# A change to a kernel

A Trainium2 kernel in raw Bass. Each change is traced through the code before it is run; then its result is given, and at the end why.

## The inputs

The reference program's inputs, by name, type and shape:

~~~text
x: float32 [6250, 64]
src: int32 [200000]
dst: int32 [200000]
edge_attr_64: float32 [200000, 64]
L0_gnn_Wl1: float32 [64, 64]
L0_gnn_bl1: float32 [64]
L0_gnn_Wr1: float32 [64, 64]
L0_gnn_br1: float32 [64]
L0_gnn_We1: float32 [64, 64]
L0_gnn_att1: float32 [64]
L0_gnn_bo1: float32 [64]
L0_gnn_Wl2: float32 [64, 64]
L0_gnn_bl2: float32 [64]
L0_gnn_Wr2: float32 [64, 64]
L0_gnn_br2: float32 [64]
L0_gnn_We2: float32 [64, 64]
L0_gnn_att2: float32 [64]
L0_gnn_bo2: float32 [64]
L0_gnn_Wskip: float32 [64, 64]
L0_gnn_bskip: float32 [64]
L1_gnn_eps: float32 []
L1_gnn_W1: float32 [64, 64]
L1_gnn_b1: float32 [64]
L1_gnn_W2: float32 [64, 64]
L1_gnn_b2: float32 [64]
L1_gnn_gamma: float32 [64]
L1_gnn_beta: float32 [64]
L2_gnn_qk_w: float32 [64, 64]
L2_gnn_qk_b: float32 [64]
L2_gnn_v_w: float32 [64, 64]
L2_gnn_v_b: float32 [64]
L2_gnn_o_w: float32 [64, 64]
L2_gnn_o_b: float32 [64]
L2_gnn_ln_g: float32 [64]
L2_gnn_ln_b: float32 [64]
L3_gnn_W1: float32 [64, 128]
L3_gnn_b1: float32 [128]
L3_gnn_W2: float32 [128, 64]
L3_gnn_b2: float32 [64]
~~~

## The kernel

This version passes the check below. Parts that the changes do not touch are left out, as marked.

~~~python
import concourse.bass as bass
from concourse import mybir
from contextlib import ExitStack
import numpy as np
F32 = mybir.dt.float32
BF16 = mybir.dt.bfloat16
I32 = mybir.dt.int32
I16 = mybir.dt.int16
ALU = mybir.AluOpType
ACT = mybir.ActivationFunctionType
AX = mybir.AxisListType
P = 128
N = 6250
D = 64
E = 200000
NT = -(-N // P)
NP = NT * P
GE = 512
GC = GE // P
NG = -(-E // GE)
EP = NG * GE
NGC = -(-NG // P)
# ... lines 23 to 29 stand in the diff
VTAB = VCOLS * P
IDLE = HB - 1
NCH = EP // P
WD = 8
PACK = 1024
SLOTS = 3
SPARE = 2
NW = NP // WD
WT = P // WD
WOVEN = NW // 2 // RING
NWC = -(-NW // P)
NWP = NWC * P
NCC = -(-NCH // P)
CODE = 128
BIAS = 1 << 15
FREE = 16
ROW = D
XR = 3 * D
LOADS = 5
FAR = 1.0e30
CEIL = 1.0e29
EPS = 1.0e-5
class Kit:
    def __init__(self, nc, ctx):
        self.nc, self.ctx = nc, ctx
    def sb(self, name, shape, dt=F32, ctx=None):
        return (ctx or self.ctx).enter_context(self.nc.sbuf_tensor(name, shape, dt))
    def ps(self, name, shape, dt=F32, ctx=None):
        return (ctx or self.ctx).enter_context(self.nc.psum_tensor(name, shape, dt))
    def sem(self, name):
        self.sems.append(self.held.enter_context(self.nc.semaphore(name)))
        return self.sems[-1]
def phase(build_phase):
    def phased(nc, k, *args, **kw):
        k.held, k.sems = ExitStack(), []
        build_phase(nc, k, *args, **kw)
        with nc.Block() as block:
            @block.gpsimd
            def _(pool):
                for sem in k.sems:
                    pool.sem_clear(sem)
# ... lines 71 to 75 left out
def load_nodes(nc, k, x_d, x_sb, ident, identb, iota_node, ones):
    s_x, s_z, s_pool = k.sem("x_loaded"), k.sem("x_zeroed"), k.sem("const_made")
    full = N // P
    with nc.Block() as block:
# ... lines 80 to 90 left out
        def _(pool):
            pool.memset(ident[:], 0.0).then_inc(s_pool, 1)
            pool.wait_ge(s_pool, 1)
            pool.affine_select(out=ident[:], in_=ident[:], compare_op=ALU.not_equal, fill=1.0, base=0,
# ... lines 95 to 107 left out
def layer_norm(nc, k, tag, src, dst, tmp, st, relu_in=False, relu_out=False, add_to=None):
    s_var, s_sd = k.sem(tag + "_var"), k.sem(tag + "_sd")
    mean, var, sd, rs = (st[:, j, :] for j in range(4))
    with nc.Block() as block:
        @block.vector
        def _(dve):
# ... lines 114 to 118 left out
            dve.tensor_scalar(mean[:, 0:NT], mean[:, 0:NT], 1.0 / D, None, ALU.mult)
            dve.drain()
            dve.tensor_tensor(dst[:], src[:], per_node(mean), ALU.subtract)
            dve.drain()
            dve.tensor_tensor(tmp[:], dst[:], dst[:], ALU.mult)
# ... lines 124 to 126 left out
            dve.tensor_scalar(var[:, 0:NT], var[:, 0:NT], 1.0 / D, EPS, ALU.mult, ALU.add).then_inc(s_var, 1)
# ... lines 128 to 130 left out
            dve.tensor_tensor(dst[:], dst[:], per_node(rs), ALU.mult)
# ... lines 132 to 143 left out
def linear(nc, k, tag, h, w_d, width, out, ident):
    s_w, s_one = k.sem(tag + "_w"), k.sem(tag + "_one")
    s_stage, s_tr, s_ht, s_mm = (k.sem(tag + x) for x in ("_staged", "_turned", "_ht", "_mm"))
    s_out = k.sem(tag + "_out")
    with ExitStack() as own:
# ... lines 149 to 151 left out
        turned = k.ps(tag + "_tp", [P, 1024], F32, own)
# ... lines 153 to 158 left out
        def _(dve):
            dve.memset(ht[D:D + 1, :], 1.0).then_inc(s_one, 1)
            with dve.Fori(0, NT // TB) as i:
                dve.tensor_copy(stage[:], h[:, bass.ds(i * TB, TB), :]).then_inc(s_stage, 1)
                dve.wait_ge(s_mm, i + 1)
                dve.tensor_copy(out[:, bass.ds(i * TB, TB), 0:width],
                                made[:, 0:TB * P].rearrange("p (t f) -> p t f", f=P)[:, :, 0:width]).then_inc(s_out, 1)
        @block.tensor
        def _(pe):
            pe.wait_ge(s_w, 16)
            pe.wait_ge(s_one, 1)
            with pe.Fori(0, NT // TB) as i:
                pe.wait_ge(s_stage, i + 1)
                pe.nop(nofuse=True)
                for j in range(TB):
                    last = pe.transpose(turned[0:D, j * P:(j + 1) * P], stage[:, j, :], ident[:])
# ... lines 175 to 181 left out
        def _(act):
            with act.Fori(0, NT // TB) as i:
                act.wait_ge(s_tr, i + 1)
                act.activation(ht[0:D, :], turned[0:D, 0:TB * P], ACT.Copy).then_inc(s_ht, 1)
@phase
def visit_list(nc, k, dstr_d, dst16_d, code_d, turns_sb, scr_d, ident):
    s_in, s_pad, s_16, s_mm, s_rt, s_bc = (k.sem("vl_" + x) for x in ("in", "pad", "i16", "minmax", "round", "bcast"))
    s_code, s_tr, s_c, s_out, s_io = (k.sem("vl_" + x) for x in ("code", "turned", "codei", "stored", "iota"))
    full = NG // P
    with ExitStack() as own:
        sb = lambda n, s, d=F32: k.sb("vl_" + n, s, d, own)
        dst = sb("dst", [P, NGC, GE], I32)
        dst16 = sb("dst16", [P, NGC, GE], I16)
# ... lines 195 to 204 left out
        step = sb("step", [P, NGP])
# ... lines 206 to 217 left out
        def _(sp):
            sp.wait_ge(s_pad, 1)
            rows = dstr_d.rearrange("(g e) -> g e", e=GE)
# ... lines 221 to 223 left out
            rows16 = dst16_d.rearrange("(g e) -> g e", e=GE)
# ... lines 225 to 241 left out
        def _(dve):
# ... lines 243 to 258 left out
            dve.tensor_tensor(whole[:, 1, :], whole[:, 1, :], whole[:, 0, :], ALU.subtract)
            dve.tensor_tensor(fits[:], lohi[:, 1, :], lohi[:, 0, :], ALU.subtract)
            dve.tensor_scalar(whole[:, 0, :], whole[:, 0, :], 2.0, None, ALU.mult)
# ... lines 262 to 266 left out
            dve.tensor_tensor(lohi[:, 0, :], lohi[:, 0, :], fits[:], ALU.mult)
            dve.tensor_tensor(whole[:], whole[:], parted[:].unsqueeze(1).to_broadcast([P, 2, NGC]), ALU.mult)
# ... lines 269 to 278 left out
            dve.tensor_tensor(starts[:], ends[:], table[:, 1, :], ALU.subtract)
            dve.drain()
            dve.scalar_tensor_tensor(base[:], starts[:], 2.0, table[:, 0, :], ALU.mult, ALU.subtract)
            dve.drain()
            dve.tensor_tensor(step[:, 1:NGP], base[:, 1:NGP], base[:, 0:NGP - 1], ALU.subtract)
            dve.tensor_copy(step[:, 0:1], base[:, 0:1])
            dve.tensor_scalar(turns_f[:, 0:1], ends[:, NGP - 1:NGP], float(DRAIN + RING - 1), None, ALU.add)
            dve.tensor_scalar(turns_f[:, 1:2], ends[:, NGP - 1:NGP], float(DRAIN + RING - 1 + P), None, ALU.add)
# ... lines 287 to 289 left out
            dve.tensor_scalar(turns_sb[:], cols_i[:, 0:1], RING.bit_length() - 1, None, ALU.arith_shift_right)
# ... lines 291 to 293 left out
            cols = dve.value_load(cols_i[0:1, 1:2], min_val=1, max_val=VCOLS)
            with dve.Fori(0, cols) as j:
                dve.tensor_scalar(junk[:], ends[:], rank[:, bass.ds(j, 1)], 0.0, ALU.is_le, ALU.add,
                                  accum_out=grp[:, bass.ds(j, 1)])
                dve.drain()
                dve.scalar_tensor_tensor(junk[:], starts[:], rank[:, bass.ds(j, 1)], step[:], ALU.is_le, ALU.mult,
                                         accum_out=off[:, bass.ds(j, 1)])
                dve.drain()
            dve.tensor_scalar(ok[:], rank[:], ends[:, NGP - 1:NGP], None, ALU.is_lt)
            dve.scalar_tensor_tensor(off[:], rank[:], 2.0, off[:], ALU.mult, ALU.subtract)
# ... lines 304 to 306 left out
            dve.scalar_tensor_tensor(grp[:], grp[:], float(CODE), off[:], ALU.mult, ALU.add)
            dve.drain()
            dve.tensor_tensor(grp[:], grp[:], ok[:], ALU.mult)
# ... lines 310 to 321 left out
def split3(dve, src, parts, rest):
    dve.tensor_copy(parts(0), src)
    dve.drain()
    dve.tensor_tensor(rest, src, parts(0), ALU.subtract)
# ... lines 326 to 328 left out
    dve.tensor_tensor(rest, rest, parts(1), ALU.subtract)
# ... lines 330 to 332 left out
class Counting:
    def __init__(self, k, ctx):
        sb = lambda n, s, d=F32: k.sb("adj_" + n, s, d, ctx)
# ... lines 336 to 343 left out
        self.tiles = sb("tiles", [P, 2, NT, WT, WD], BF16)
@phase
def adjacency_plan(nc, k, dstr_d, srcc_d, dstc_d, mm_d, wt_d, plan):
    s_in, s_mm, s_rt, s_bc, s_win, s_wt, s_tab = (k.sem("adj_" + x) for x in
                                                  ("in", "mm", "round", "bcast", "win", "wt", "tab"))
    s_cols, s_iota, s_set = k.sem("adj_cols"), k.sem("adj_iota"), k.sem("adj_set")
# ... lines 350 to 352 left out
    with ExitStack() as prep:
# ... lines 354 to 400 left out
        def _(dve):
# ... lines 402 to 417 left out
            dve.scalar_tensor_tensor(key[:, 0:NCH], key[:, 0:NCH], float(NT), part[:], ALU.mult, ALU.add)
            dve.wait_ge(s_iota, 1)
            dve.tensor_scalar(down[:], up[:], -1.0, BIG + 1.0, ALU.mult, ALU.add)
# ... lines 421 to 423 left out
            for a in range(NWC):
                dve.tensor_scalar(junk[:], ranges[:, 1, 0:NCH], wlo[:, a:a + 1], None, ALU.is_ge)
                dve.drain()
                dve.scalar_tensor_tensor(cond[:], ranges[:, 0, 0:NCH], whi[:, a:a + 1], junk[:], ALU.is_le, ALU.mult)
                dve.drain()
                dve.tensor_tensor_reduce(junk[:], cond[:], down[:], 1.0, 0.0, ALU.mult, ALU.max, accum_out=first[:, a:a + 1])
                dve.drain()
                dve.tensor_tensor_reduce(junk[:], cond[:], up[:], 1.0, 0.0, ALU.mult, ALU.max, accum_out=last[:, a:a + 1])
                dve.drain()
            dve.tensor_scalar(first[:], first[:], -1.0, BIG, ALU.mult, ALU.add)
# ... lines 434 to 439 left out
            dve.tensor_tensor(last[:], last[:], first[:], ALU.subtract)
# ... lines 441 to 447 left out
            dve.scalar_tensor_tensor(first[:], first[:], float(PACK), last[:], ALU.mult, ALU.add)
# ... lines 449 to 452 left out
def gat_tables(nc, k, tag, xlr, rows_d, xr_d):
    s_row, s_xr, s_out = k.sem(tag + "_rows"), k.sem(tag + "_xr"), k.sem(tag + "_rows_out")
# ... lines 455 to 458 left out
        none = k.sb(tag + "_none", [HALF, XR], BF16, own)
        block = own.enter_context(nc.Block())
        @block.vector
        def _(dve):
            dve.memset(none[:], 0.0)
            dve.tensor_copy(rows[:], xlr[:, :, 0:D])
            dve.drain().then_inc(s_row, 1)
            split3(dve, xlr[:, :, D:2 * D], lambda j: xr3[:, :, j, :], rest[:])
            dve.drain().then_inc(s_xr, 1)
        @block.sync
        def _(sp):
            sp.wait_ge(s_row, 1)
            sp.dma_start(rows_d.rearrange("(t p) f -> p t f", p=P), rows[:]).then_inc(s_out, 16)
            sp.dma_start(xr_d[HB:HB + 1, :, :].rearrange("b p f -> (b p) f"), none[:]).then_inc(s_out, 16)
            sp.wait_ge(s_xr, 1)
            for j in range(2):
                sp.dma_start(xr_d[0:HB, :, :].rearrange("(t b) p f -> b p t f", b=2)[j],
                             xr3[HALF * j:HALF * (j + 1), :, :, :].rearrange("p t q f -> p t (q f)")).then_inc(s_out, 16)
            sp.wait_ge(s_out, 64)
@phase
def gat_edges(nc, k, tag, ea_d, src_d, dst16_d, code_d, rows_d, xr_d, we_d, att_d, acc, top, ident,
# ... lines 480 to 487 stand in the diff
    s_used = [k.sem(f"{tag}_used_{x}") for x in ("first", "even", "odd")]
    s_window, s_empty, s_stored = (k.sem(f"{tag}_{x}") for x in ("window", "emptied", "stored"))
    w_first = second * (NW // 2)
    s_set, s_tab, s_w = k.sem(tag + "_set"), k.sem(tag + "_tab"), k.sem(tag + "_wts")
    def count(name, step, visit_delay):
        return step - visit_delay + delay[name] + 1 + FREE
    def window_chunks(eng, regs, w):
        eng.reg_load(regs[1], plan.wtab[0:1, bass.ds(w, 1)])
        eng.reg_alu(regs[0], regs[1], PACK.bit_length() - 1, ALU.logical_shift_right)
        eng.reg_alu(regs[1], regs[1], PACK - 1, ALU.bitwise_and)
        return eng.snap(regs[1], min_val=1, max_val=NCH // 2)
    with ExitStack() as own:
        sb = lambda n, sh, d=F32: k.sb(f"{tag}_{n}", sh, d, own)
        codes = sb("codes", [1, VTAB], I16)
        idx = sb("idx", [P, RING, GC], I32)
# ... lines 503 to 518 stand in the diff
        none = sb("none", [P, WD * NT], BF16)
        att = sb("att", [P, 2, P])
        mps = [k.ps(f"{tag}_mps{j}", [P, 512], F32, own) for j in range(2)]
        sps = [k.ps(f"{tag}_sps{j}", [P, 512], F32, own) for j in range(2)]
        tps = k.ps(f"{tag}_tps", [P, 512], F32, own)
        aps = k.ps(f"{tag}_aps", [P, 512], F32, own)
        counts = [k.ps(f"{tag}_counts{j}", [P, 512], F32, own) for j in range(2)]
        block = own.enter_context(nc.Block())
        @block.sync
        def _(sp):
            sp.dma_start(codes[:], code_d.rearrange("(a b) -> a b", a=1)).then_inc(s_tab, 16)
            sp.dma_start(we[:], we_d).then_inc(s_w, 16)
            sp.dma_start(att[:], att_d).then_inc(s_w, 16)
            sp.wait_ge(s_tab, 16)
            sp.wait_ge(s_set, 3)
            group = sp.alloc_register(tag + "_group")
            pair = sp.alloc_register(tag + "_sp_pair")
            half = [sp.alloc_register(f"{tag}_half{j}") for j in range(2)]
            turns = sp.value_load(turns_sb[0:1, 0:1], min_val=1, max_val=VTAB // RING)
            with sp.Fori(0, turns) as i:
                for u in range(RING):
                    step = i * RING + u
                    if u % 2 == 0:
                        sp.reg_load(pair, words[0:1, bass.ds(i * (RING // 2) + u // 2, 1)])
                    sp.reg_alu(group, pair, CODE.bit_length() - 1 + 16 * (u % 2), ALU.logical_shift_right)
                    sp.reg_add(group, group, BIAS // CODE)
                    sp.reg_alu(group, group, 2 * BIAS // CODE - 1, ALU.bitwise_and)
                    g = sp.snap(group, min_val=0, max_val=NG - 1)
                    sp.reg_alu(half[1], pair, 16 * (u % 2), ALU.logical_shift_right)
                    sp.reg_alu(half[1], half[1], CODE - 1, ALU.bitwise_and)
                    sp.reg_add(half[0], half[1], 1)
                    sp.reg_alu(half[0], half[0], CODE - 2, ALU.bitwise_and)
# ... lines 551 to 557 stand in the diff
                    for j in range(2):
                        sp.dma_start(xr[HALF * j:HALF * (j + 1), u, :],
                                     xr_d[bass.ds(blocks[j], 1), :, :]).then_inc(s_ld[u], 16)
        @block.gpsimd
        def _(pool):
            turns = pool.value_load(turns_sb[0:1, 0:1], min_val=1, max_val=VTAB // RING)
            pool.wait_ge(s_set, 3)
# ... lines 565 to 570 stand in the diff
                                                bass.IndirectOffsetOnAxis(ap=idx[:, u, c:c + 1], axis=0)
                                                ).then_inc(s_g[u], 16)
        @block.vector
        def _(dve):
            dve.memset(rows[:], 1.0)
            dve.memset(hit[:], 0.0)
            dve.memset(none[:], 0.0)
            dve.memset(xr[:], 0.0)
            dve.memset(miss[:], FAR)
            dve.memset(relu[:], 0.0)
            dve.memset(ea[:], 0.0)
            dve.memset(masked[:], FAR)
# ... lines 583 to 593 stand in the diff
            for n in ("masked", "relu", "top", "acc"):
                dve.sem_inc(s[n], FREE)
            dve.wait_ge(s_set, 3)
# ... lines 597 to 603 stand in the diff
            pair_turn, here = dve.alloc_register(tag + "_dve_pairs"), dve.alloc_register(tag + "_dve_chunk")
            span = [here, dve.alloc_register(tag + "_dve_span")]
            dve.reg_mov(pair_turn, 1)
            def hot(slot, w):
                c = dve.snap(here, min_val=0, max_val=NCH + SPARE - 1)
                dve.tensor_scalar(plan.hot_lo[:, slot, :], plan.iota_lo[:], plan.low[:, bass.ds(c, 1)], None, ALU.is_equal)
                dve.tensor_scalar(plan.hot_key[:, slot, :], plan.iota_key[:], plan.winbase[:, bass.ds(w, 1)],
                                  plan.key[:, bass.ds(c, 1)], ALU.add, ALU.is_equal).then_inc(s_hot[slot], 1)
            def count_edges(step):
                w = step + w_first
                pairs = window_chunks(dve, span, w)
                dve.wait_ge(s_used[0], step + 1)
                hot(0, w)
                with dve.Fori(0, pairs):
                    turn = dve.snap(pair_turn, min_val=1, max_val=1 << 24)
                    for b in range(2):
                        dve.reg_add(here, here, 1)
                        dve.wait_ge(s_used[1 + b], turn)
                        hot(1 + b, w)
# ... lines 623 to 676 stand in the diff
            for n in ("fifth", "weight", "evac"):
                act.sem_inc(s[n], FREE)
            act.sem_inc(s_set, 1)
            act.wait_ge(s_set, 3)
            turns = act.value_load(turns_sb[0:1, 0:1], min_val=1, max_val=VTAB // RING)
# ... lines 682 to 701 stand in the diff
                to = plan.tiles[:, bass.ds(slot, 1), :, part, :]
                act.activation(to.rearrange("p a h d -> p (a h) d"),
                               counts[u % 2][:, 0:WD * NT].rearrange("p (d h) -> p h d", h=NT), ACT.Copy).then_inc(s_empty, 1)
            def store(step, turn, to, what):
                act.wait_ge(s_empty, step + 3)
                act.wait_ge(s_stored, turn)
                act.dma_start(to, what).then_inc(s_stored, 16)
            half = NT // 2
            def half_tile(first_step, slot):
                a = WT // 2 * second
                for u in range(RING):
                    visit(first_step + u, u)
                    empty(first_step + u, u, slot, a + u)
                with nc.allow_non_contiguous_dma(reason="half a tile, once"):
                    store(first_step + RING - 1, (half * (1 - second)) * 16 + 16,
                          adj_d[half, :, :].rearrange("p (h w d) -> p h (w d)", w=WT, d=WD)[:, :, a * WD:(a + WT // 2) * WD],
                          plan.tiles[:, slot, :, a:a + WT // 2, :].rearrange("p h w d -> p h (w d)"))
            if second:
                half_tile(0, 1)
            with act.Fori(0, half) as i:
                slot = act.snap(i & 1, min_val=0, max_val=1)
                for u in range(2 * RING):
                    step = i * (2 * RING) + (u + RING * second)
                    visit(step, u)
                    empty(step, u, slot, u)
                store(step, (i + second) * 16 + 16,
                      adj_d[bass.ds(i + (half + 1) * second, 1), :, :].rearrange("a p f -> (a p) f"),
                      plan.tiles[:, bass.ds(slot, 1), :, :, :].rearrange("p a h w d -> p (a h w d)"))
            if not second:
                half_tile(half * 2 * RING, 0)
            with act.Fori(WOVEN, turns) as i:
                for u in range(RING):
                    visit(i * RING + u, u)
            act.wait_ge(s_stored, (half + 1) * 16 + 16)
        @block.tensor
        def _(pe):
            pe.wait_ge(s_w, 32)
            for n in ("message", "score", "turned", "sum"):
                pe.sem_inc(s[n], FREE)
            pe.sem_inc(s_set, 1)
            pe.wait_ge(s_set, 3)
            turns = pe.value_load(turns_sb[0:1, 0:1], min_val=1, max_val=VTAB // RING)
            for sem in s_used:
                pe.sem_inc(sem, 1)
            pair_turn = pe.alloc_register(tag + "_pe_pairs")
            span = [pe.alloc_register(f"{tag}_pe_span{j}") for j in range(2)]
            pe.reg_mov(pair_turn, 1)
            def count_edges(step, bank):
                def add(slot, start):
                    return pe.matmul(bank[:, 0:WD * NT], plan.hot_lo[:, slot, :], plan.hot_key[:, slot, :], start=start,
                                     stop=False)
                pairs = window_chunks(pe, span, step + w_first)
                pe.wait_ge(s_empty, step + 1)
                pe.wait_ge(s_hot[0], step + 1)
                add(0, True).then_inc(s_used[0], 1)
                with pe.Fori(0, pairs):
                    turn = pe.snap(pair_turn, min_val=1, max_val=1 << 24)
                    for b in range(2):
                        pe.wait_ge(s_hot[1 + b], turn)
                        add(1 + b, False).then_inc(s_used[1 + b], 1)
                    pe.reg_add(pair_turn, pair_turn, 1)
                pe.matmul(bank[:, 0:WD * NT], none[:, 0:P], none[:], start=False, stop=True).then_inc(s_window, 1)
# ... lines 764 to 799 stand in the diff
                    last.then_inc(s["sum"], 1)
            with pe.Fori(0, WOVEN) as i:
                turn(i, True)
            with pe.Fori(WOVEN, turns) as i:
                turn(i, False)
@phase
def gat_merge(nc, k, tag, acc, top):
    s_diff, s_exp = k.sem(tag + "_merge_diff"), k.sem(tag + "_merge_exp")
    with ExitStack() as own:
        odd = k.sb(tag + "_odd_top", [P, NT], F32, own)
        both = k.sb(tag + "_both_top", [P, NT], F32, own)
        fall = k.sb(tag + "_merge_fall", [P, 2, NT], F32, own)
        wide = acc[:].rearrange("p (t b) f -> p t b f", b=2)
        tops = top[:].rearrange("p (t b) -> p t b", b=2)
        scale = lambda p, j, a: fall[p, j, a:NT].unsqueeze(2).to_broadcast([p.stop - p.start, NT - a, D + 1])
        low, high, every = slice(0, HALF), slice(HALF, P), slice(0, P)
        block = own.enter_context(nc.Block())
        @block.vector
        def _(dve):
            dve.memset(odd[:], CEIL)
            dve.drain()
# ... lines 821 to 825 left out
            dve.tensor_tensor(fall[:, 0, :], both[:], tops[:, :, 0], ALU.subtract)
            dve.tensor_tensor(fall[:, 1, :], both[:], odd[:], ALU.subtract)
            dve.drain().then_inc(s_diff, 1)
            dve.wait_ge(s_exp, 1)
            dve.tensor_tensor(wide[:, :, 0, :], wide[:, :, 0, :], scale(every, 0, 0), ALU.mult)
            dve.tensor_tensor(wide[low, 0:NT - 1, 1, :], wide[low, 0:NT - 1, 1, :], scale(low, 1, 1), ALU.mult)
            dve.tensor_tensor(wide[high, :, 1, :], wide[high, :, 1, :], scale(high, 1, 0), ALU.mult)
# ... lines 833 to 836 left out
        def _(act):
            act.wait_ge(s_diff, 1)
            act.activation(fall[:], fall[:], ACT.Exp).then_inc(s_exp, 1)
def gat_mean(nc, k, acc, out, bias_sb, st, add=None):
    with nc.Block() as block:
        @block.vector
        def _(dve):
            whole = acc[:].rearrange("p (t b) f -> p t b f", b=2)[:, :, 0, :]
# ... lines 845 to 848 left out
            dve.tensor_tensor(out[:], whole[:, :, 0:D], per_node(st[:, 1, :]), ALU.mult)
# ... lines 850 to 855 left out
def propagate(nc, k, tag, adj_d, parts, out, deg):
    PIECE = 7
    NPC = NT // PIECE
    s_in = [k.sem(f"{tag}_in{j}") for j in range(NPC)]
    s_mm, s_st, s_out, s_use = (k.sem(tag + x) for x in ("_mm", "_staged", "_out", "_used"))
    W = 3 * D + 1
    with ExitStack() as own:
# ... lines 863 to 868 left out
        def _(sp):
            with sp.Fori(0, NT) as t:
                for c in range(NPC):
                    sp.wait_ge(s_use, t * NPC + (c + 1))
                    sp.dma_start(adj[:, c, :], adj_d[bass.ds(t, 1), :, c * PIECE * P:(c + 1) * PIECE * P]).then_inc(s_in[c], 16)
        @block.tensor
        def _(pe):
            pe.sem_inc(s_use, NPC)
# ... lines 877 to 885 left out
            with pe.Fori(0, NT // 2) as i:
# ... lines 887 to 890 left out
        def _(act):
            act.sem_inc(s_st, 2)
            def tile(t, b):
                act.wait_ge(s_use, t * NPC + 2 * NPC)
                act.wait_ge(s_out, t + 1)
                act.activation(stage[:, b, :], banks[b][:, 0:W], ACT.Copy).then_inc(s_st, 1)
            with act.Fori(0, NT // 2) as i:
# ... lines 898 to 901 left out
        def _(dve):
            dve.sem_inc(s_out, 2)
            def tile(t, b):
                dve.wait_ge(s_st, t + 3)
                dve.tensor_tensor(tmp[:, b, :], stage[:, b, D:2 * D], stage[:, b, 2 * D:3 * D], ALU.add)
                if deg is not None:
                    dve.tensor_copy(deg[:, bass.ds(t, 1)], stage[:, b, 3 * D:W])
                dve.drain()
                dve.tensor_tensor(out[:, bass.ds(t, 1), :].rearrange("p a f -> p (a f)"), stage[:, b, 0:D],
                                  tmp[:, b, :], ALU.add).then_inc(s_out, 1)
            with dve.Fori(0, NT // 2) as i:
# ... lines 913 to 915 left out
def to_parts(nc, k, tag, src, parts, scale=None):
    with ExitStack() as own:
# ... lines 918 to 920 left out
        def _(dve):
            if scale is not None:
                dve.tensor_tensor(src[:], src[:], per_node(scale), ALU.mult)
# ... lines 924 to 927 left out
def mlp(nc, k, tag, h, wa_d, hid, wb_d, bias_row, out, ident):
    s_w, s_one, s_stage, s_tr, s_ht, s_m1, s_h2, s_mm = (k.sem(tag + x) for x in (
# ... lines 930 to 933 left out
    with ExitStack() as own:
# ... lines 935 to 939 left out
        turned = k.ps(tag + "_tp", [P, 1024], F32, own)
# ... lines 941 to 948 left out
        def _(dve):
# ... lines 950 to 953 left out
            with dve.Fori(0, NT // TB) as i:
                dve.tensor_copy(stage[:], h[:, bass.ds(i * TB, TB), :]).then_inc(s_stage, 1)
                dve.wait_ge(s_mm, i + 1)
                dve.nop(nofuse=True)
                dve.tensor_copy(out[:, bass.ds(i * TB, TB), 0:D],
# ... lines 959 to 961 left out
        def _(pe):
            pe.wait_ge(s_w, 32)
            pe.wait_ge(s_one, 1)
            with pe.Fori(0, NT // TB) as i:
                pe.wait_ge(s_stage, i + 1)
                pe.nop(nofuse=True)
                for j in range(TB):
                    last = pe.transpose(turned[0:D, j * P:(j + 1) * P], stage[:, j, :], ident[:])
# ... lines 970 to 979 left out
        def _(act):
            with act.Fori(0, NT // TB) as i:
                act.wait_ge(s_tr, i + 1)
                act.activation(ht[0:D, :], turned[0:D, 0:nodes], ACT.Copy).then_inc(s_ht, 1)
# ... lines 984 to 986 left out
def batch_norm(nc, k, z, h, x, ones, gb_d):
    s_g, s_sq, s_mm, s_var, s_sd, s_row, s_bp = (k.sem("bn_" + n) for n in
                                                 ("gb", "sq", "sums", "var", "sd", "row", "bcast"))
    lastp = N - (NT - 1) * P
    with ExitStack() as own:
        sb = lambda n, s: k.sb("bn_" + n, s, F32, own)
# ... lines 993 to 996 left out
        row = sb("row", [1, 2, D])
# ... lines 998 to 1003 left out
        def _(sp):
            sp.dma_start(gb[:], gb_d.rearrange("(o a) b -> o a b", o=1)).then_inc(s_g, 16)
        @block.vector
        def _(dve):
            dve.memset(sums[:], 0.0)
            dve.tensor_tensor(sq[:], z[:], z[:], ALU.mult)
# ... lines 1010 to 1015 left out
            dve.tensor_scalar(bc[:, 0, :], tot[:, 0:D], 1.0 / N, None, ALU.mult)
            dve.drain()
            dve.tensor_tensor(z[:], z[:], wide(bc[:, 0, :]), ALU.subtract)
            dve.drain()
            dve.tensor_tensor(sq[:], z[:], z[:], ALU.mult)
# ... lines 1021 to 1026 left out
            dve.tensor_scalar(st[:, 0, :], tot[0:1, 64:64 + D], 1.0 / N, EPS, ALU.mult, ALU.add).then_inc(s_var, 1)
            dve.wait_ge(s_sd, 1)
            dve.reciprocal(st[:, 2, :], st[:, 1, :])
            dve.wait_ge(s_g, 16)
            dve.drain()
            dve.tensor_tensor(row[:, 0, :], st[:, 2, :], gb[:, 0, :], ALU.mult)
# ... lines 1033 to 1037 left out
            dve.tensor_tensor(z[:], z[:], wide(bc[:, 0, :]), ALU.mult)
# ... lines 1039 to 1056 left out
def attention(nc, k, adj_d, qkv, out, identb):
# ... lines 1058 to 1065 left out
    s_set, s_tr, s_qt = k.sem("at_set"), k.sem("at_turned"), k.sem("at_qt")
    s_in = [k.sem(f"at_in{j}") for j in range(2)]
    s_q, s_s, s_e, s_w, s_sum, s_out = (k.sem("at_" + n) for n in ("query", "score", "exp", "weight", "sum", "out"))
    with ExitStack() as own:
# ... lines 1070 to 1072 left out
        with ExitStack() as prep:
            split = k.sb("at_split", [P, NT, 3, D], BF16, prep)
            stage = k.sb("at_stage", [P, 5, P], BF16, prep)
            turned = k.ps("at_turned", [P, 5, P], BF16, prep)
            block = prep.enter_context(nc.Block())
            @block.vector
            def _(dve):
# ... lines 1080 to 1085 left out
                with dve.Fori(0, NT) as t:
                    dve.tensor_copy(halves[:, 0:3, :], split[:, bass.ds(t, 1), :, :].rearrange("p t c f -> p (t c) f"))
# ... lines 1088 to 1093 left out
                    dve.nop(nofuse=True)
                    dve.tensor_copy(src[:, :, bass.ds(t, 1), :].rearrange("p a t n -> p a (t n)"), turned[:, 0:2, :])
                    dve.tensor_copy(ask[:, bass.ds(t, 1), :, :].rearrange("p t c n -> p (t c) n"), turned[:, 2:5, :])
                    dve.drain()
            @block.tensor
            def _(pe):
                with pe.Fori(0, NT) as t:
                    pe.wait_ge(s_set, t + 1)
                    pe.nop(nofuse=True)
                    for j in range(5):
                        last = pe.transpose(turned[:, j, :], stage[:, j, :], identb[:])
# ... lines 1105 to 1110 left out
        sps = [k.ps(f"at_s{j}", [P, 512], F32, own) for j in range(4)]
# ... lines 1112 to 1114 left out
        def _(sp):
            def tile(t, n, b):
                sp.wait_ge(s_out, t + 1)
                sp.dma_start(adj[:, b, :], adj_d[bass.ds(t, 1), :, :].rearrange("a p f -> (a p) f")).then_inc(s_in[b], 16)
            with sp.Fori(0, NT // 2) as i:
# ... lines 1120 to 1123 left out
        def _(pe):
            pe.sem_inc(s_sum, FREE)
            def tile(t, b):
# ... lines 1127 to 1135 left out
                for j, (a, z) in enumerate(quads):
                    pe.wait_ge(s_e, t * NQD + (back(j) + 1 + FREE))
                    for c in range(a, z):
                        to = sps[j % 4][:, (c - a) * P:(c - a + 1) * P]
# ... lines 1140 to 1147 left out
            with pe.Fori(0, NT // 2) as i:
# ... lines 1149 to 1152 left out
        def _(act):
            act.sem_inc(s_e, FREE)
            def tile(t, b):
                for j, (a, z) in enumerate(quads):
                    act.wait_ge(s_s, t * NQD + (j + 1))
                    act.wait_ge(s_w, t * NQD + (back(j) + 1 + FREE))
                    act.activation(ex[:, j % 4, 0:(z - a) * P], sps[j % 4][:, 0:(z - a) * P], ACT.Exp,
                                   scale=1.0 / 8.0).then_inc(s_e, 1)
            with act.Fori(0, NT // 2) as i:
# ... lines 1162 to 1165 left out
        def _(dve):
            dve.sem_inc(s_w, FREE)
            dve.sem_inc(s_out, 2)
            dve.tensor_copy(query[:, 0, :, :], ask[:, 0, :, :]).then_inc(s_q, 1)
            def tile(t, n, b, more):
                if more:
                    dve.tensor_copy(query[:, 1 - b, :, :], ask[:, bass.ds(t + 1, 1), :, :].rearrange("p a c n -> p (a c) n")).then_inc(s_q, 1)
                dve.wait_ge(s_in[b], n * 16 + 16)
                for j, (a, z) in enumerate(quads):
# ... lines 1175 to 1180 left out
                    dve.tensor_tensor(wt[:, j % 4, 0:w], e, adj[:, b, a * P:z * P], ALU.mult).then_inc(s_w, 1)
# ... lines 1182 to 1186 left out
                dve.tensor_scalar(out[:, bass.ds(t, 1), :].rearrange("p a f -> p (a f)"), ops[b][:, 0:D], den[:, 1:2],
                                  None, ALU.mult).then_inc(s_out, 1)
            with dve.Fori(0, NT // 2) as i:
# ... lines 1190 to 1192 left out
def add_wide(nc, k, x, y, scale=None, shift=None, relu=False):
    with nc.Block() as block:
        @block.vector
        def _(dve):
            if scale is not None:
                dve.tensor_tensor(y[:], y[:], scale[:].unsqueeze(1).to_broadcast([P, NT, D]), ALU.mult)
# ... lines 1199 to 1202 left out
def gin_input(nc, k, z, h, eps_sb):
    with nc.Block() as block:
        @block.vector
        def _(dve):
            dve.tensor_scalar(eps_sb[:], eps_sb[:], 1.0, None, ALU.add)
            dve.drain()
            dve.scalar_tensor_tensor(z[:], h[:], eps_sb[:, 0:1], z[:], ALU.mult, ALU.add)
@phase
def degree_scale(nc, k, deg, dinv):
    s_d, s_r = k.sem("deg_plus"), k.sem("deg_root")
# ... lines 1213 to 1222 left out
def gcn_output(nc, k, z, y, dinv, bias=None, x=None):
    with nc.Block() as block:
        @block.vector
        def _(dve):
            dve.tensor_tensor(z[:], z[:], y[:], ALU.add)
            dve.drain()
            dve.tensor_tensor(z[:], z[:], per_node(dinv), ALU.mult)
            if bias is not None:
                dve.drain()
                dve.tensor_tensor(z[:], z[:], bias[:].unsqueeze(1).to_broadcast([P, NT, D]), ALU.add)
# ... lines 1233 to 1235 left out
def build(nc, ins, out_d, stage):
    ctx = ExitStack()
    with ctx:
# ... lines 1239 to 1248 left out
        node = lambda n, c, w=D, d=F32: k.sb(n, [P, NT, w], d, c)
        x = node("x_sb", ctx)
        h = node("h_sb", ctx)
# ... lines 1252 to 1255 left out
        turns = k.sb("turns", [P, 1], I32)
# ... lines 1257 to 1261 left out
        visit_list(nc, k, ins["dst_row"], dst16_d, code_d, turns, scr_d, ident)
        def norm(tag, src, dst, **kw):
            with ExitStack() as own:
                layer_norm(nc, k, tag, src, dst, node(tag + "_tmp", own), stats, **kw)
        norm("ln0", x, h, relu_out=True)
        with ExitStack() as lay:
            plan = Counting(k, lay)
            adjacency_plan(nc, k, ins["dst_row"], ins["src_c"], ins["dst_c"], mm_d, wt_d, plan)
            g = node("g_sb", lay)
            for n in (1, 2):
                tag = f"gat{n}"
                with ExitStack() as edges:
                    with ExitStack() as own:
                        xlr = node(tag + "_xlr", own, 2 * D)
                        linear(nc, k, tag + "_lin", h if n == 1 else g, ins[f"wlr{n}"], 2 * D, xlr, ident)
                        gat_tables(nc, k, tag + "_tab", xlr, rows_d, xr_d)
                    acc = k.sb(tag + "_acc", [P, HB, D + 1], F32, edges)
                    top = k.sb(tag + "_top", [P, HB], F32, edges)
                    gat_edges(nc, k, tag, ins["ea"], ins["src_g"], dst16_d.rearrange("(g e) -> g e", e=GE), code_d,
                              rows_d, xr_d, ins[f"we{n}"], ins[f"att{n}"], acc, top, ident, iota_node, turns, plan, adj_d, n - 1)
                    gat_merge(nc, k, tag, acc, top)
                    if n == 1:
                        gat_mean(nc, k, acc, g, vec["bo1"], stats)
                    else:
                        with ExitStack() as own:
                            skip = node("skip", own)
                            linear(nc, k, "skip", h, ins["wskip"], D, skip, ident)
                            gat_mean(nc, k, acc, g, vec["bo2"], stats, skip)
# ... lines 1290 to 1298 left out
        parts = node("parts", ctx, 3 * D + 1, BF16)
        z = node("z_sb", ctx)
# ... lines 1301 to 1310 left out
        with ExitStack() as own:
            qkv = node("qkv", own, 2 * D)
# ... lines 1313 to 1322 left out
        to_parts(nc, k, "gcn1", h, parts, scale=dinv)
# ... lines 1324 to 1326 left out
        to_parts(nc, k, "gcn2", h, parts, scale=dinv)
# ... lines 1328 to 1336 left out
def load_vectors(nc, k, ins, vec, eps_sb):
    s = k.sem("vectors_in")
# ... lines 1339 to 1346 left out
def store_nodes(nc, k, x, out_d):
    s = k.sem("stored")
# ... lines 1349 to 1355 left out
def lay_out(i):
# ... lines 1357 to 1362 left out
    o["src_g"] = src.reshape(NG, GC, P).transpose(0, 2, 1)
    o["src_c"] = src.reshape(EP // P, P).T
    o["dst_c"] = dst.reshape(EP // P, P).T
    o["ea"] = ea.reshape(NG, 2, GE // 2, D).transpose(0, 1, 3, 2).reshape(NG, P, GE // 2)
# ... lines 1367 to 1404 left out
~~~

## The check

Each version is built for the chip and then run in the instruction-level simulator with its race detector on. The run must end, and the outputs must be finite and agree with the reference within bounds. A version can fail by a data race, a semaphore race, a deadlock, NaN or inf, wrong values, a read of memory that it has not written, or a refusal by the build. The simulator fills memory that was never written with NaN and refuses most reads of bytes that still belong to an earlier tile.

## Change 1, to the kernel above

~~~diff
--- before.py
+++ after.py
@@ -23,7 +23,8 @@
 NGP = NGC * P
 TB = 7
 RING = 8
-DRAIN = 5
+DRAIN = 4
+TURN = 4
 HB = 2 * NT
 HALF = P // 2
 VCOLS = -(-(NG * NT + 2 * RING + DRAIN) // P)
@@ -480,8 +481,9 @@
               iota_node, turns_sb, plan, adj_d, second):
     names = ("masked", "message", "fifth", "relu", "score", "top", "weight", "turned", "evac", "sum", "acc")
     s = {n: k.sem(f"{tag}_{n}") for n in names}
-    delay = {"masked": 0, "message": 1, "fifth": 1, "relu": 1, "score": 2, "top": 2, "weight": 2, "turned": 3,
-             "evac": 3, "sum": 4, "acc": 5}
+    delay = {"masked": 0, "message": 0, "fifth": 0, "relu": 1, "score": 1, "top": 2, "weight": 2, "turned": 2, "evac": 2,
+             "sum": 3, "acc": 4}
+    s_loaded = k.sem(tag + "_loaded")
     s_ld = [k.sem(f"{tag}_in{j}") for j in range(RING)]
     s_g = [k.ctx.enter_context(nc.semaphore(f"{tag}_rows{j}")) for j in range(RING)]
     s_hot = [k.sem(f"{tag}_hot_{x}") for x in ("first", "even", "odd")]
@@ -503,16 +505,15 @@
         rows = sb("rows", [P, RING, GC, D + 1])
         dstb = sb("dstb", [P, RING, GE], I16)
         ea = sb("ea", [P, RING, GE // 2])
-        hit = sb("hit", [P, 2, GE], BF16)
+        hit = sb("hit", [P, 4, GE], BF16)
         miss = sb("miss", [P, 4, GE], BF16)
         xr = sb("xr", [P, RING, XR], BF16)
         relu = sb("relu", [P, 2, GE // 2])
         masked = sb("masked", [P, 2, GE])
         wts = sb("weights", [P, 2, GE])
         wtsT = sb("weightsT", [P, 2, GE])
-        gmax = sb("gmax", [P, 2])
         newtop = sb("newtop", [P, 2])
-        fall = sb("fall", [P, 2])
+        oldtop = sb("oldtop", [P, 4])
         shrink = sb("shrink", [P, 4])
         words = codes[:].bitcast(I32)
         we = sb("we", [P, P])
@@ -551,7 +552,7 @@
                     sp.reg_alu(half[1], half[1], CODE - 2, ALU.bitwise_and)
                     sp.reg_add(half[1], half[1], 1)
                     blocks = [sp.snap(half[0], min_val=0, max_val=HB), sp.snap(half[1], min_val=1, max_val=HB - 1)]
-                    sp.wait_ge(s["sum"], count("sum", step, RING))
+                    sp.wait_ge(s["message"], count("message", step, RING))
                     sp.dma_start(idx[:, u, :], src_d[bass.ds(g, 1), :, :]).then_inc(s_ld[u], 16)
                     sp.dma_start(dstb[:, u, :], dst16_d[bass.ds(g, 1), :].to_broadcast([P, GE])).then_inc(s_ld[u], 16)
                     sp.dma_start(ea[:, u, :], ea_d[bass.ds(g, 1), :, :]).then_inc(s_ld[u], 16)
@@ -565,6 +566,8 @@
             with pool.Fori(0, turns) as i:
                 for u in range(RING):
                     pool.wait_ge(s_ld[u], i * (16 * LOADS) + 16 * LOADS)
+                    pool.sem_inc(s_loaded, 1)
+                    pool.wait_ge(s["sum"], count("sum", i * RING + u, RING))
                     pool.nop(nofuse=True)
                     for c in range(GC):
                         pool.indirect_dma_start(rows[:, u, c, 0:ROW], None, rows_d,
@@ -583,11 +586,13 @@
             dve.memset(wts[:], 0.0)
             dve.memset(wtsT[:], 0.0)
             dve.memset(newtop[:], 0.0)
-            dve.memset(fall[:], 0.0)
+            dve.memset(oldtop[:], 0.0)
             dve.memset(shrink[:], 0.0)
             dve.memset(acc[:], 0.0)
             dve.memset(top[:], CEIL)
             dve.memset(aps[:, 0:D + 1], 0.0)
+            dve.memset(mps[1][:, 0:GE // 2], 0.0)
+            dve.memset(sps[0][:], 0.0)
             dve.wait_ge(s_w, 32)
             dve.tensor_scalar(att[:], att[:], -1.0, None, ALU.mult)
             dve.drain().then_inc(s_set, 1)
@@ -597,7 +602,7 @@
             dve.wait_ge(s_tab, 16)
             turns = dve.value_load(turns_sb[0:1, 0:1], min_val=1, max_val=VTAB // RING)
             carry = [dve.alloc_register(f"{tag}_t{j}") for j in range(DRAIN)]
-            fresh = [dve.alloc_register(f"{tag}_f{j}") for j in range(RING)]
+            fresh = [dve.alloc_register(f"{tag}_f{j}") for j in range(TURN)]
             pair = dve.alloc_register(tag + "_dve_pair")
             for r in carry:
                 dve.reg_mov(r, IDLE)
@@ -623,54 +628,48 @@
                     dve.reg_add(pair_turn, pair_turn, 1)
             def turn(i, woven):
                 tiles = [dve.snap(r, min_val=0, max_val=IDLE) for r in carry]
-                for u in range(RING):
-                    step = i * RING + u
+                for u in range(TURN):
+                    step = i * TURN + u
                     if u % 2 == 0:
-                        dve.reg_load(pair, words[0:1, bass.ds(i * (RING // 2) + u // 2, 1)])
+                        dve.reg_load(pair, words[0:1, bass.ds(i * (TURN // 2) + u // 2, 1)])
                     else:
                         dve.reg_alu(pair, pair, 16, ALU.logical_shift_right)
                     dve.reg_alu(fresh[u], pair, CODE - 1, ALU.bitwise_and)
                     tiles.append(dve.snap(fresh[u], min_val=0, max_val=IDLE))
                     t = tiles[-1]
-                    tm, ta = tiles[-3], tiles[-6]
+                    tm, ta = tiles[-3], tiles[-5]
                     node = iota_node[:, bass.ds(t, 1)]
-                    dve.wait_ge(s_ld[u], i * (16 * LOADS) + 16 * LOADS)
-                    dve.wait_ge(s_g[u], i * (16 * GC) + 16 * GC)
-                    dve.wait_ge(s["message"], count("message", step, 2))
-                    dve.wait_ge(s["score"], count("score", step, 4))
+                    near = dstb[:, bass.ds((i & 1) * TURN + u, 1), :].rearrange("p a e -> p (a e)")
+                    dve.drain()
+                    dve.tensor_copy(oldtop[:, (u - 2) % 4:(u - 2) % 4 + 1], top[:, bass.ds(tm, 1)])
+                    dve.wait_ge(s_loaded, step + 1)
+                    dve.wait_ge(s["message"], count("message", step, 4))
                     dve.nop(nofuse=True)
-                    dve.tensor_scalar(hit[:, u % 2, :], dstb[:, u, :], node, None, ALU.is_equal)
-                    dve.tensor_scalar(miss[:, u % 4, :], dstb[:, u, :], node, FAR, ALU.not_equal, ALU.mult
+                    dve.tensor_scalar(hit[:, u % 4, :], near, node, None, ALU.is_equal)
+                    dve.tensor_scalar(miss[:, u % 4, :], near, node, FAR, ALU.not_equal, ALU.mult
                                       ).then_inc(s["masked"], 1)
-                    dve.wait_ge(s["sum"], count("sum", step, 5))
-                    a = acc[:, bass.ds(ta, 1), :].rearrange("p a f -> p (a f)")
-                    dve.scalar_tensor_tensor(a, a, shrink[:, (u - 5) % 4:(u - 5) % 4 + 1],
-                                             aps[:, 0:D + 1], ALU.mult, ALU.add).then_inc(s["acc"], 1)
-                    if woven:
-                        count_edges(step)
-                    dve.wait_ge(s["message"], count("message", step, 1))
                     dve.wait_ge(s["fifth"], count("fifth", step, 1))
-                    dve.nop(nofuse=True)
                     j = (u - 1) % 2
                     dve.tensor_tensor(relu[:, j, :], mps[j][:, 0:GE // 2], relu[:, j, :], ALU.max).then_inc(s["relu"], 1)
                     dve.wait_ge(s["score"], count("score", step, 2))
                     dve.wait_ge(s["weight"], count("weight", step, 4))
                     dve.nop(nofuse=True)
-                    j = (u - 2) % 2
-                    dve.tensor_tensor_reduce(masked[:, j, :], sps[j][:], miss[:, (u - 2) % 4, :], 1.0, CEIL,
-                                             ALU.add, ALU.min, accum_out=gmax[:, j:j + 1])
-                    dve.drain()
-                    dve.tensor_tensor(newtop[:, j:j + 1], top[:, bass.ds(tm, 1)], gmax[:, j:j + 1], ALU.min)
-                    dve.drain()
-                    dve.tensor_tensor(fall[:, j:j + 1], newtop[:, j:j + 1], top[:, bass.ds(tm, 1)], ALU.subtract
-                                      ).then_inc(s["top"], 1)
+                    j, o = (u - 2) % 2, (u - 2) % 4
+                    dve.tensor_tensor_reduce(masked[:, j, :], sps[j][:], miss[:, o, :], 1.0, oldtop[:, o:o + 1],
+                                             ALU.add, ALU.min, accum_out=newtop[:, j:j + 1]).then_inc(s["top"], 1)
+                    dve.wait_ge(s["sum"], count("sum", step, 4))
+                    a = acc[:, bass.ds(ta, 1), :].rearrange("p a f -> p (a f)")
+                    dve.scalar_tensor_tensor(a, a, shrink[:, u % 4:u % 4 + 1],
+                                             aps[:, 0:D + 1], ALU.mult, ALU.add).then_inc(s["acc"], 1)
                     dve.drain()
                     dve.tensor_copy(top[:, bass.ds(tm, 1)], newtop[:, j:j + 1])
+                    if woven:
+                        count_edges(step)
                 for r, t in zip(carry, tiles[-DRAIN:]):
                     dve.reg_mov(r, t)
-            with dve.Fori(0, WOVEN) as i:
+            with dve.Fori(0, WOVEN * RING // TURN) as i:
                 turn(i, True)
-            with dve.Fori(WOVEN, turns) as i:
+            with dve.Fori(WOVEN * RING // TURN, dve.snap(turns * (RING // TURN), min_val=1)) as i:
                 turn(i, False)
         @block.scalar
         def _(act):
@@ -682,20 +681,21 @@
             act.sem_inc(s_empty, 2)
             act.sem_inc(s_stored, 16)
             def visit(step, u):
-                j = (u - 1) % 2
-                act.wait_ge(s["message"], count("message", step, 1))
-                act.wait_ge(s["score"], count("score", step, 3))
-                act.activation(relu[:, j, :], mps[j][:, 0:GE // 2], ACT.Copy, scale=0.2).then_inc(s["fifth"], 1)
                 j = (u - 2) % 2
                 act.wait_ge(s["top"], count("top", step, 2))
                 act.wait_ge(s["turned"], count("turned", step, 4))
                 act.activation(wts[:, j, :], masked[:, j, :], ACT.Exp, bias=newtop[:, j:j + 1], scale=-1.0)
                 act.wait_ge(s["acc"], count("acc", step, 6))
-                act.activation(shrink[:, (u - 2) % 4:(u - 2) % 4 + 1], fall[:, j:j + 1], ACT.Exp)
+                act.activation(shrink[:, (u - 2) % 4:(u - 2) % 4 + 1], oldtop[:, (u - 2) % 4:(u - 2) % 4 + 1], ACT.Exp,
+                               bias=newtop[:, j:j + 1], scale=-1.0)
                 act.drain().then_inc(s["weight"], 1)
-                j = (u - 3) % 2
-                act.wait_ge(s["turned"], count("turned", step, 3))
-                act.wait_ge(s["sum"], count("sum", step, 5))
+                j = u % 2
+                act.wait_ge(s["message"], count("message", step, 0))
+                act.wait_ge(s["score"], count("score", step, 2))
+                act.activation(relu[:, j, :], mps[j][:, 0:GE // 2], ACT.Copy, scale=0.2).then_inc(s["fifth"], 1)
+                j = (u - 2) % 2
+                act.wait_ge(s["turned"], count("turned", step, 2))
+                act.wait_ge(s["sum"], count("sum", step, 4))
                 act.activation(wtsT[:, j, :], tps[:], ACT.Copy).then_inc(s["evac"], 1)
             def empty(step, u, slot, part):
                 act.wait_ge(s_window, step + 1)
@@ -764,36 +764,38 @@
             def turn(i, woven):
                 for u in range(RING):
                     step = i * RING + u
-                    v, j = (u - 1) % RING, (u - 1) % 2
-                    pe.wait_ge(s["masked"], count("masked", step, 1))
-                    pe.wait_ge(s["relu"], count("relu", step, 3))
+                    v, j = u, u % 2
+                    pe.wait_ge(s["masked"], count("masked", step, 0))
+                    pe.wait_ge(s["relu"], count("relu", step, 2))
+                    pe.wait_ge(s_g[v], i * (16 * GC) + 16 * GC)
+                    pe.nop(nofuse=True)
                     pe.matmul(mps[j][:, 0:GE // 2], we[:], ea[:, v, :], start=True, stop=False)
                     for q in range(3):
                         for h in range(2):
                             pe.matmul(mps[j][64 * h:64 * h + 64, 0:GE // 2], xr[:, v, q * D:(q + 1) * D],
-                                      hit[:, j, h * (GE // 2):(h + 1) * (GE // 2)], start=False, stop=False)
+                                      hit[:, u % 4, h * (GE // 2):(h + 1) * (GE // 2)], start=False, stop=False)
                     for c in (0, 2, 1, 3):
                         last = pe.matmul(mps[j][64 * (c // 2):64 * (c // 2) + 64, P * (c % 2):P * (c % 2) + P],
                                          rows[:, v, c, 0:D], ident[:], start=False, stop=(c % 2 == 1))
                     last.then_inc(s["message"], 1)
-                    j = (u - 2) % 2
-                    pe.wait_ge(s["relu"], count("relu", step, 2))
-                    pe.wait_ge(s["top"], count("top", step, 4))
+                    j = (u - 1) % 2
+                    pe.wait_ge(s["relu"], count("relu", step, 1))
+                    pe.wait_ge(s["top"], count("top", step, 3))
                     for h in range(2):
                         last = pe.matmul(sps[j][:, h * (GE // 2):(h + 1) * (GE // 2)], att[:, h, :], relu[:, j, :],
                                          start=True, stop=True)
                     last.then_inc(s["score"], 1)
                     if woven:
                         count_edges(step, counts[u % 2])
-                    j = (u - 3) % 2
-                    pe.wait_ge(s["weight"], count("weight", step, 3))
-                    pe.wait_ge(s["evac"], count("evac", step, 4))
+                    j = (u - 2) % 2
+                    pe.wait_ge(s["weight"], count("weight", step, 2))
+                    pe.wait_ge(s["evac"], count("evac", step, 3))
                     for c in range(GC):
                         last = pe.transpose(tps[:, c * P:(c + 1) * P], wts[:, j, c * P:(c + 1) * P], ident[:])
                     last.then_inc(s["turned"], 1)
-                    j, v = (u - 4) % 2, (u - 4) % RING
-                    pe.wait_ge(s["evac"], count("evac", step, 4))
-                    pe.wait_ge(s["acc"], count("acc", step, 5))
+                    j, v = (u - 3) % 2, (u - 3) % RING
+                    pe.wait_ge(s["evac"], count("evac", step, 3))
+                    pe.wait_ge(s["acc"], count("acc", step, 4))
                     for c in range(GC):
                         last = pe.matmul(aps[:, 0:D + 1], wtsT[:, j, c * P:(c + 1) * P], rows[:, v, c, 0:D + 1],
                                          start=(c == 0), stop=(c == GC - 1))
~~~

### Trace

1. Hunks in order.
- Constants: `DRAIN` 5→4 and a new `TURN = 4`. VCOLS and the turn count depend on DRAIN.
- `delay` table shortened, `s_loaded` added.
- Buffers: `hit` 2→4 slots, `gmax` and `fall` gone, `oldtop` [P,4] new.
- SP: slot reuse waits `message` instead of `sum`.
- Pool: `s_loaded` increment and a `sum` wait.
- DVE: initial memsets of `oldtop`, `mps[1]`, `sps[0]`; the turn becomes 4 visits long and is reordered.
- ACT: reordered, and `shrink` comes from `oldtop`.
- PE: every stage moves one visit earlier and takes over the `s_g` wait.

2. Sizes. NT=49, NG=391. VCOLS = ceil((19159+16+4)/128) = ceil(19179/128) = 150, and with 5 it was also 150. The turn count is (visits+4+7)>>3, that is ceil((visits+4)/8). The last acc, for visit V-1, falls in step V+3, so V+4 steps suffice. WOVEN = 784//2//8 = 49; the DVE runs 98 woven turns of 4 = 392 steps, matching PE and ACT.

3. Do the DVE indices agree with the 8-visit turns elsewhere? The word index is i*2+u//2, and i=1,u=0 gives word 2, which holds steps 4 and 5. `near` uses `(i & 1) * TURN + u`: step 5 is i=1,u=1, slot 5; step 8 is i=2,u=0, slot 0. At u=0 the list has four carried tiles plus one, so `tiles[-3]` is visit step-2 and `tiles[-5]` is step-4. At u=3 these are fresh[1] and carry[3], again step-2 and step-4. The unbounded `snap(turns * ..., min_val=1)` gives at most 4800 turns; 4799*2+1 = 9599, the last of 9600 words. How the builder bounds it is not printed.

4. Loads. SP refills slot u after `count("message", step, 8)`, which is step+9. Steps 0 to 7 pass on FREE=16; step 8 needs 17, message 0. That message waits `masked` of its visit (dstb read) and `s_g[v]` (idx read by the gather), and itself reads `ea` and `xr`. Rows alone live longer, until the sum: the pool waits `count("sum", step, 8)`, step+12. Step 5 needs 17, PE step 0, which reads rows slot (0-3)%8=5. That early read is guarded exactly.

5. Did removal of the DVE wait on `s_ld` lose the loads? Pool waits `s_ld[u]` at i*80+80, then does `sem_inc(s_loaded, 1)`, and DVE waits step+1 before reading `near`. PE reaches `ea` and `xr` through `masked`. The next increments of `s_ld[u]` need message step-8, which needs the gather issued after Pool's own wait, so no later increment can meet that wait early. For `s_g[v]`, next-turn gathers need `sum` of step-8, after PE's wait.

6. First trips on PSUM. DVE step 0 reads mps[1] and sps[0], both in the new memsets. Step 1 reads sps[1] after score ≥17, which PE writes in its step 0 as visit -1, from relu[1], zeroed and then maxed with mps[1]. `oldtop` starts from top[IDLE]=CEIL and newtop becomes CEIL, so shrink is exp(0). No NaN enters there. The memsets precede `s_set`, which all engines await.

7. Buffer reuse, middle step s.
- hit[s%4]: DVE waits message s-4.
- mps[s%2]: PE waits relu s-2, which follows fifth s-2.
- relu: ACT waits score s-2.
- sps[(s-1)%2]: PE waits top s-3.
- masked and newtop: DVE waits weight s-4.
- wts: ACT waits turned s-4; wtsT waits sum s-4.
- tps: PE waits evac s-3; aps: PE waits acc s-4.
- shrink[(s-2)%4]: ACT waits acc s-6, and acc reads slot u%4 for visit s-4.
- oldtop[(s-2)%4] was last read by ACT for visit s-6; DVE at s-1 waited weight s-5.

Each pair has a closing wait.

8. Is there a cycle of waits? DVE step s needs fifth s-1 (ACT step s-1), score s-2 and sum s-4 (both PE step s-1). PE step s needs masked s, relu s-1, weight s-2 and acc s-4, all reached from DVE step s or ACT step s's first part. ACT step s needs top s-2 first, then message s, then turned s-2. Woven counting sits at the end of the DVE step; PE reaches its half after score s-1, whose relu and top came earlier on DVE. PE's count needs `s_empty` from ACT two steps back. No cycle appears.

9. The DVE's own chain. `top` is copied at the end of a step, and the next step opens with `dve.drain()` before reading it into `oldtop`. `newtop` is written by the reduce, and a drain precedes the copy to `top`. The acc read-modify-write has both drains between steps. What orders `oldtop`? The line `dve.tensor_copy(oldtop[...], top[...])` follows the opening drain. Then come waits, a nop, hit, miss and the relu maximum; then the reduce reads `oldtop[:, o:o + 1]` as a [P,1] scalar of the same slot, (u-2)%4. No drain stands between.

10. Could a semaphore close it? Before the reduce DVE waits `s_loaded` step+1, message s-4, fifth s-1, score s-2 and weight s-4. At s=20 these are raised by Pool's load for 20, message 16, fifth 19, score 18 and weight 16. None depends on DVE's copy in step 20; the first increment after that copy is `masked` 20, whose consumer is message 20, on which none of those waits rests. A nop is handled by the sequencer and shows no completion.

11. How serious is that? The Trainium skill's Vector engine page says the automatic pipeline flush does not make a same-engine read-after-write safe, citing a [P,1] scalar operand read stale. It also reports that one intervening op removed the effect, and three stand here, so silicon values would probably be right. That is a measurement, not an ordering edge. The old code drained between `gmax` and its use and between newtop and `fall`; propagate drains even after an intervening `deg` copy. A detector that goes by declared ordering would report the pair, in every step.

12. New operands. `tensor_tensor_reduce` previously took constant CEIL and now takes an fp32 [P,1] SBUF scalar beside one PSUM and one SBUF tensor; pointer scalars do not count as PSUM inputs, and the one PSUM input is allowed. Whether the builder accepts a pointer there is not printed. ACT's bias pointer is used as before. exp(newtop-oldtop) equals the old `fall`, so values hold.

13. Weighing. Cross-engine ordering, indices and values all close. What remains open is the DVE write of `oldtop` and its read in the same step with neither drain nor semaphore, met on step 0. The forecast is a race report there; a pass remains well possible if three intervening ops count as order.

Verdict before the run: it fails with a data race (chance of passing: 45 in 100).

### Result

The version failed with a data race.

~~~text
RaceCondition: Single-core race (core 0)
READ(gat1_oldtop) without proper synchronization with prior op WRITE(gat1_oldtop) which is DVE instruction #166, but this READ is only synchronized with DVE instructions through #165.
Prior Instruction I-1313 : DVE TensorCopy out=[dt.float32@gat1_oldtop_set+2:[[4, 128], [1, 1]]] in=[dt.float32@gat1_top_set:R[DVE_tmp_1316][[98, 128], [1, 1]]] 
Current Instruction I-1352 : DVE TENSOR_TENSOR_REDUCE_ADD_MIN out=[dt.float32@gat1_masked_set:[[1024, 128], [1, 512]], dt.float32@gat1_newtop_set:[[2, 128], [1, 1]]] in=[dt.float32@gat1_sps0_set:[[512, 128], [1, 512]], dt.bfloat16@gat1_miss_set+1024:[[2048, 128], [1, 512]], dt.float32@gat1_oldtop_set+2:[[4, 128], [1, 1]], 1] isa_opcode=174 verify=True op_name=TENSOR_TENSOR_REDUCE_ADD_MIN rd1_en=True subdim=0 shape=CustomDveShape.TTSS imm2=0.0 row=2 perf_max=0 stateful=False 
~~~

## Trying a fix

Step 9 found it: I-1313, the `oldtop` copy, is DVE instruction #166, and I-1352, the reduce, reads the same element (+2, `u` = 0) synchronized only through #165. A repair must complete the copy first; a drain directly behind it flushes just that small write.

~~~diff
--- before.py
+++ after.py
@@ -643,4 +643,5 @@
                     dve.drain()
                     dve.tensor_copy(oldtop[:, (u - 2) % 4:(u - 2) % 4 + 1], top[:, bass.ds(tm, 1)])
+                    dve.drain()
                     dve.wait_ge(s_loaded, step + 1)
                     dve.wait_ge(s["message"], count("message", step, 4))
~~~

The new drain completes the `oldtop` write before the reduce reads it, and the `top` increment then also covers that write for ACT. It waits on no semaphore, so no cycle or count changes, and no space is taken. The remaining risk is a second fault hidden behind step 0, in the shortened pipeline or the moved load waits; the recounted first trips and slot reuses close, so a pass is likely. Chance of passing: 82 in 100.

The patched version passed the check.

The run confirms that `dve.drain()` directly behind the copy clears the report and that no second fault showed; the patched version was not run on a chip. The patch cures the fault: the drain orders the write before the read, whichever ops stand between. The rest of the change stays.

## Why change 1 failed

The rule that decides the case, from the message, is that DVE program order does not order a write before a later read. The Trainium skill's Vector engine page likewise says the automatic flush does not make a same-engine read-after-write safe.

On a chip, the same page measures a stale [P,1] scalar operand between consecutive ops and says one intervening DVE op removes it; three stand here. So likely only the checker objects (not run on a chip).

In the passing kernel `oldtop` did not exist; the reduce took the constant `CEIL`, and `top` was read after a drain.

The trace in hindsight. One phrase is false and changes nothing: step 12 says that exp(newtop-oldtop) equals the old `fall`, but `fall` held the difference newtop minus top, and exp(newtop-oldtop) equals its exponential, the old `shrink`. The values still hold. Steps 9 and 10 decided the case and hold: the pair was found, and each wait before the reduce was tested against the copy. The result settles step 13's doubt: three intervening ops do not count as order for the checker. It also settles step 12's open point, since the reduce with an `oldtop` scalar was built and reached the race detector. Step 3 left the bound of `turns` to the builder; the patched version, which adds only the drain, passed, so no second fault showed there.

To carry over. When a DVE instruction reads what an earlier DVE instruction wrote, as here where a constant operand became a [P,1] tile, look for a drain, or a wait that rests on that write, between the write and the read; intervening ops and waits on older events do not order the pair for the checker.
